# A change to a kernel

A Trainium2 kernel in raw Bass. Each change is traced through the code before it is run; then its result is given, and at the end why.

## The inputs

From the reference program:

~~~python
kernel_name = 'mk_xattn_ffn_d1_seqx_r8_1ece05'
~~~

The reference program's inputs, by name, type and shape:

~~~text
x: float32 [16, 256, 128]
ctx_768: float32 [16, 64, 96]
L0_xattn_Wq: float32 [128, 128]
L0_xattn_bq: float32 [128]
L0_xattn_Wk: float32 [96, 128]
L0_xattn_bk: float32 [128]
L0_xattn_Wv: float32 [96, 128]
L0_xattn_bv: float32 [128]
L0_xattn_Wo: float32 [128, 128]
L0_xattn_bo: float32 [128]
L0_ffn_gate_w: float32 [64, 128]
L0_ffn_gate_bias: float32 [64]
L0_ffn_eg_w: float32 [64, 64, 128]
L0_ffn_eu_w: float32 [64, 64, 128]
L0_ffn_ed_w: float32 [64, 128, 64]
L0_ffn_sg_w: float32 [128, 128]
L0_ffn_su_w: float32 [128, 128]
L0_ffn_sd_w: float32 [128, 128]
~~~

## The kernel

This version passes the check below. Parts that the changes do not touch are left out, as marked.

~~~python
from contextlib import ExitStack
import numpy as np
import concourse.bass as bass
from concourse import mybir
F32 = mybir.dt.float32
BF16 = mybir.dt.bfloat16
I32 = mybir.dt.int32
U32 = mybir.dt.uint32
ALU = mybir.AluOpType
ACT = mybir.ActivationFunctionType
AX = mybir.AxisListType
P = 128
B = 16
TPB = 2
TOK = TPB * P
KV = 64
D = 128
DC = 96
NH = 16
DH = D // NH
HP = NH // 2
VW = 2 * (DH + 1)
E = 64
INTER = 64
G = 8
TG = 4
TOPK = 6
QUAD = 4
SLOTS = 4
PAGES = E + B * TOK * TOPK // P
NQ = PAGES // QUAD
PC = D + 2
FILL = B * TOK * TOPK // P // B
FIRST_FILL = PAGES % FILL
FILLS_AHEAD = 1 + (E - FIRST_FILL) // FILL + 1
NO_CODE = 1000000
SCALE = 1.0 / float(np.sqrt(DH))
EPS = 1e-5
BIG = 3.0e38
TAKEN = -1.0e38
ROUTE_STEPS = 20
PLACE_STEPS = 21
NCONST = 9
MADE = 12
def build(nc, x, ctx_rows, wq, bq, wk, bk, wv, bv, wo, bo, gate_w, gate_bias, eg, eu, ed, sg, su, sd, out, pages, results):
    with ExitStack() as ctx:
        def sb(name, shape, dt=F32):
            return ctx.enter_context(nc.sbuf_tensor(name, shape, dt))
        def ps(name, cols):
            return ctx.enter_context(nc.psum_tensor(name, [P, cols], F32))
        def sem(name):
            return ctx.enter_context(nc.semaphore(name))
        bank_s = [ps(f"bank_s{j}", 1024) for j in range(TPB)]
        bank_q = ps("bank_q", 512)
# ... lines 55 to 68 left out
        before = sb("before", [P, P])
# ... lines 70 to 90 left out
        empty = sb("empty", [P, FILL, PC])
        ctx_s = sb("ctx_s", [P, DC])
        raw_w = sb("raw_w", [P, 6, P])
        st1 = sb("st1", [P, TPB, 6])
        mv1 = sb("mv1", [P, TPB, 2])
        ve1 = sb("ve1", [P, TPB])
        rstd1 = sb("rstd1", [P, TPB])
        st2 = sb("st2", [P, TPB, 6])
# ... lines 99 to 107 left out
        v_blk = sb("v_blk", [P, HP, VW])
# ... lines 109 to 157 left out
        ctx_in, raw_in, prefilled = sem("ctx_in"), sem("raw_in"), sem("prefilled")
# ... lines 159 to 161 left out
        st1_done, mv1_done, ve1_done, rstd1_done = sem("st1_done"), sem("mv1_done"), sem("ve1_done"), sem("rstd1_done")
        st2_done, mv2_done, ve2_done, rstd2_done = sem("st2_done"), sem("mv2_done"), sem("ve2_done"), sem("rstd2_done")
        xn_ready, xb_ready, xt_done, xts_ready = sem("xn_ready"), sem("xb_ready"), sem("xt_done"), sem("xts_ready")
        qkv_done, k_ready, q_ready = sem("qkv_done"), sem("k_ready"), sem("q_ready")
        kexp_ready, vblk_ready = sem("kexp_ready"), sem("vblk_ready")
        scores_done, mx_done, shifted, p_ready = sem("scores_done"), sem("mx_done"), sem("shifted"), sem("p_ready")
        pt_done, pt_ready, pv_done = sem("pt_done"), sem("pt_ready"), sem("pv_done")
# ... lines 169 to 171 left out
        logit_done, sig_ready, route, chosen_ready = sem("logit_done"), sem("sig_ready"), sem("route"), sem("chosen_ready")
        ranks_done, ranks_ready, placed = sem("ranks_done"), sem("ranks_ready"), sem("placed")
        payload_x, code_ready, spared = sem("payload_x"), sem("code_ready"), sem("spared")
        scattered = [sem(f"scattered{t}") for t in range(TPB)]
        wgu_done, wgu_ready, wd_done, wd_ready = sem("wgu_done"), sem("wgu_ready"), sem("wd_done"), sem("wd_ready")
        page_in = [sem(f"page_in{j}") for j in range(SLOTS)]
        y_out = [sem(f"y_out{j}") for j in range(SLOTS)]
# ... lines 179 to 188 left out
        ed_v = ed.rearrange("(w e) h i -> w h e i", e=4)
        fill_v = pages[FIRST_FILL * P:PAGES * P, :].rearrange("(k p r) c -> k p (r c)", p=P, r=FILL)
        quad_v = pages.rearrange("(q g p) c -> q p g c", g=QUAD, p=P)
        ys_v = results.rearrange("(t p k) h -> p t k h", p=P, k=TOPK)
        def line(ap):
            return ap.rearrange("(a n) -> a n", a=1)
        def col(ap):
            return ap.rearrange("(p a) -> p a", a=1)
        def stages(b):
            if not isinstance(b, int):
                return True, True, True, True, True
            return b + 2 < B, b + 1 < B, 0 <= b < B, 1 <= b <= B, 2 <= b
        def phase1(body):
            for b in range(-1, 3):
                body(b)
            return range(3, B - 2), range(B - 2, B + 2)
        block = ctx.enter_context(nc.Block())
        @block.sync
        def _(sp):
            def load_ctx(b):
                for half in range(2):
                    sp.dma_start(ctx_s[half * KV:(half + 1) * KV, :], ctx_rows[bass.ds(b, 1), :, :].rearrange(
                        "a s d -> (a s) d")).then_inc(ctx_in, 16)
            def load_raw(w):
                sp.dma_start(raw_w[:, 0:2, :], eg_v[bass.ds(w, 1), :, :, :].rearrange(
                    "a p j h -> (a p) j h")).then_inc(raw_in, 16)
                sp.dma_start(raw_w[:, 2:4, :], eu_v[bass.ds(w, 1), :, :, :].rearrange(
                    "a p j h -> (a p) j h")).then_inc(raw_in, 16)
                sp.dma_start(raw_w[:, 4:6, :].rearrange("p j (e i) -> p (j e) i", e=2), ed_v[
                    bass.ds(w, 1), :, :, :].rearrange("a h e i -> (a h) e i")).then_inc(raw_in, 16)
            def prefill(k):
                sp.dma_start(fill_v[bass.ds(k, 1), :, :].rearrange("k p c -> (k p) c"),
                             empty[:, :, :].rearrange("p r c -> p (r c)")).then_inc(prefilled, 16)
            sp.dma_start(xb[:, 0:TPB, :], x_v[:, 0:TPB, :]).then_inc(x_first, 16)
            load_ctx(0)
            for dst, src in ((wq_s, wq), (wk_s, wk), (wv_s, wv), (bq_s, col(bq)), (bk_s, col(bk)), (bv_s, col(bv)), (wo_s, wo)):
                sp.dma_start(dst[:, :], src).then_inc(const_in, 16)
            for dst, src, n in ((bo_s, bo, D), (gb_s, gate_bias, E)):
                sp.dma_start(dst[:, :], line(src).to_broadcast([P, n])).then_inc(const_in, 16)
            sp.dma_start(gw_raw[:, :], gate_w).then_inc(gate_in, 16)
            sp.dma_start(xb[:, TPB:, :], x_v[:, TPB:, :]).then_inc(x_rest, 16)
            sp.dma_start(raw_w[:, 0, :], sg).then_inc(raw_in, 16)
            sp.dma_start(raw_w[:, 2, :], su).then_inc(raw_in, 16)
            sp.dma_start(raw_w[:, 4, :], sd).then_inc(raw_in, 16)
            sp.wait_ge(empty_ready, 1)
            sp.dma_start(pages[0:FIRST_FILL * P, :].rearrange("(p r) c -> p (r c)", p=P),
                         empty[:, 0:FIRST_FILL, :].rearrange("p r c -> p (r c)")).then_inc(prefilled, 16)
            for k in range(FILLS_AHEAD - 1):
                sp.wait_ge(prefilled, 16 * (k + 1))
                prefill(k)
            with sp.Fori(0, B - 1) as b:
                sp.wait_ge(prefilled, 16 * (b + FILLS_AHEAD))
                prefill(b + (FILLS_AHEAD - 1))
                sp.wait_ge(xt_done, b + 1)
                load_ctx(b + 1)
                sp.wait_ge(wd_done, b + 1)
                load_raw(b)
            sp.wait_ge(wd_done, B)
            load_raw(B - 1)
            for t in range(TPB):
                sp.wait_ge(scattered[t], 16 * TOPK * B)
            def load_quads(i, first):
                for j in range(SLOTS):
                    q = i * SLOTS + j
                    if not first:
                        sp.wait_ge(code_ready, q - SLOTS + 1)
                    sp.dma_start(pg[j][:, :, :], quad_v[bass.ds(q, 1), :, :, :].rearrange(
                        "a p g c -> (a p) g c")).then_inc(page_in[j], 16)
            load_quads(0, True)
            with sp.Fori(1, NQ // SLOTS) as i:
                load_quads(i, False)
            for j in range(SLOTS):
                sp.wait_ge(y_out[j], 16 * QUAD * NQ // SLOTS)
            sp.wait_ge(gu_done, NQ)
            def load_results(i, first):
                for j in range(SLOTS):
                    n = i * SLOTS + j
                    if not first:
                        sp.wait_ge(summed, n - SLOTS + 1)
                    sp.dma_start(ys[j], ys_v[:, bass.ds(n * 2, 2), :, :]).then_inc(ys_in[j], 16)
            load_results(0, True)
            with sp.Fori(1, B // SLOTS) as i:
                load_results(i, False)
            sp.wait_ge(out_done, 16 * B)
        @block.gpsimd
        def _(pool):
            pool.memset(ident[:, :], 0.0).then_inc(zeroed, 1)
            pool.memset(v_blk[:, :, :], 0.0).then_inc(zeroed, 1)
            pool.memset(before[:, :], 1.0).then_inc(zeroed, 1)
            pool.memset(head_mask[:, :], 1.0).then_inc(zeroed, 1)
# ... lines 279 to 288 left out
            pool.affine_select(out=head_mask[:, :], in_=head_mask[:, :], compare_op=ALU.is_ge, fill=0.0, base=0,
                               pattern=[[-DH, NH]], channel_multiplier=1).then_inc(halved, 1)
            pool.wait_ge(halved, 1)
            pool.affine_select(out=head_mask[:, :], in_=head_mask[:, :], compare_op=ALU.is_ge, fill=0.0, base=DH - 1,
                               pattern=[[DH, NH]], channel_multiplier=-1).then_inc(made, 1)
            pool.iota(iota_e[:, :], [[1, E]], base=0, channel_multiplier=0,
                      allow_small_or_imprecise_dtypes=True).then_inc(made, 1)
# ... lines 296 to 300 left out
            def rstd(n, mv_done, ve_done, rstd_done, mv, ve, r):
                pool.wait_ge(mv_done, TPB * (n + 1))
                pool.tensor_tensor(ve[:, :], mv[:, :, 1], eps_s[:, :], ALU.add).then_inc(ve_done, 1)
                pool.wait_ge(ve_done, n + 1)
                pool.tensor_tensor(r[:, :], ve[:, :], minus_half[:, :], ALU.pow).then_inc(rstd_done, 1)
            def add_biases(n):
                pool.wait_ge(xn_ready, TPB * (n + 1))
                xt = xb[:, bass.ds(TPB * n, TPB), :]
                pool.tensor_tensor(xt, xt, bias_s[:, :].unsqueeze(1).to_broadcast([P, TPB, D]), ALU.add).then_inc(xb_ready, 1)
            def expand_k(n):
                pool.wait_ge(k_ready, n + 1)
                pool.tensor_tensor(k_exp[:, :, :], k_t[:, :].unsqueeze(1).to_broadcast([P, NH, KV]),
                                   head_mask[:, :].unsqueeze(2).to_broadcast([P, NH, KV]),
                                   ALU.mult).then_inc(kexp_ready, 1)
            def wait_payload(n, t):
                if t == 0:
                    pool.wait_ge(spared, n)
                pool.wait_ge(placed, PLACE_STEPS * (TPB * n + t + 1))
                pool.wait_ge(payload_x, TPB * n + t + 1)
                pool.wait_ge(prefilled, 16 * (n + FILLS_AHEAD))
            def scatter(t):
                for k in range(TOPK):
                    pool.indirect_dma_start(out=pages[:, :], out_offset=bass.IndirectOffsetOnAxis(
                        ap=place_i[t][:, k:k + 1], axis=0), in_=payload[t][:, k, :], in_offset=None,
                        bounds_check=PAGES * P - 1, oob_is_err=False).then_inc(scattered[t], 16)
            def body(b):
                s0, s1, s2, s3, s4 = stages(b)
                if s0:
                    rstd(b + 2, mv1_done, ve1_done, rstd1_done, mv1, ve1, rstd1)
                if s3:
                    rstd(b - 1, mv2_done, ve2_done, rstd2_done, mv2, ve2, rstd2)
                if s1:
                    expand_k(b + 1)
                if s4:
                    wait_payload(b - 2, 0)
                    pool.tensor_tensor(spare[:, :], zeros[:, 0:1], zeros[:, 0:1], ALU.add).then_inc(spared, 1)
                    scatter(0)
                    wait_payload(b - 2, 1)
                if s1:
                    if isinstance(b, int) and b == -1:
                        pool.wait_ge(bias_ready, 1)
                    add_biases(b + 1)
                if s4:
                    scatter(1)
            rstd(0, mv1_done, ve1_done, rstd1_done, mv1, ve1, rstd1)
            loop, last = phase1(body)
            with pool.Fori(loop.start, loop.stop) as b:
                body(b)
            for b in last:
                body(b)
            def quads(i):
                for j in range(SLOTS):
                    q = i * SLOTS + j
                    pool.wait_ge(code_ready, q + 1)
                    pool.wait_ge(y_ready, q + 1)
                    pool.wait_ge(spared, q + B)
                    pool.tensor_tensor(spare[:, :], zeros[:, 0:1], zeros[:, 0:1], ALU.add).then_inc(spared, 1)
                    for g in range(QUAD):
                        pool.indirect_dma_start(out=results[:, :], out_offset=bass.IndirectOffsetOnAxis(
                            ap=codes[j][:, g:g + 1], axis=0), in_=y_s[j][:, g, :], in_offset=None,
                            bounds_check=B * TOK * TOPK - 1, oob_is_err=False).then_inc(y_out[j], 16)
            with pool.Fori(0, NQ // SLOTS) as i:
                quads(i)
        @block.scalar
        def _(act):
            def copy(dst, src):
                return act.activation(dst, src, ACT.Copy)
            def transposed_x(n):
                act.wait_ge(xt_done, n + 1)
                copy(xn_t[:, :], bank_q[:, 0:TOK]).then_inc(xts_ready, 1)
                copy(ctx_t[:, :], bank_q[0:DC, TOK:TOK + P]).then_inc(xts_ready, 1)
            def evacuate_qk(n):
                act.wait_ge(qkv_done, n + 1)
                act.activation(k_t[:, :], bank_q[:, TOK:TOK + KV], ACT.Identity, bias=bk_s[:, 0:1]).then_inc(k_ready, 1)
                act.activation(q_t[:, :], bank_q[:, 0:TOK], ACT.Identity, bias=bqs_s[:, 0:1], scale=SCALE).then_inc(q_ready, 1)
            def v_blocks(n):
                act.wait_ge(qkv_done, n + 1)
                act.wait_ge(pv_done, n)
                for h in range(2):
                    rows = slice(h * KV, (h + 1) * KV)
                    copy(v_blk[rows, :, h * (DH + 1):h * (DH + 1) + DH],
                         bank_q[rows, TOK + KV:TOK + KV + D].rearrange("p (a h d) -> p a h d", h=2, d=DH)[:, :, h, :]).then_inc(
                             vblk_ready, 1)
            def transposed_x2(n):
                act.wait_ge(x2t_done, n + 1)
                copy(x2_t[:, :], bank_r[:, 0:TOK]).then_inc(x2t_ready, 1)
                copy(x_all[:, bass.ds(n * TOK, TOK)], bank_r[:, 0:TOK]).then_inc(x2t_ready, 1)
            def exps(b, j):
                act.wait_ge(shifted, TPB * b + j + 1)
                act.activation(p_s[:, j, :], p_s[:, j, :], ACT.Exp).then_inc(p_ready, 1)
            def copy_pt(b, j):
                act.wait_ge(pt_done, TPB * b + j + 1)
                copy(p_t[:, j, :], bank_s[j][:, :]).then_inc(pt_ready, 1)
            def sigmoid_exp(n):
                act.wait_ge(logit_done, n + 1)
                act.activation(sig[:, :, :].rearrange("p t e -> p (t e)"), bank_r[:, TOK:TOK + TPB * E], ACT.Exp,
                               scale=-1.0).then_inc(sig_ready, 1)
            def copy_ranks(n):
                act.wait_ge(ranks_done, n + 1)
                act.wait_ge(placed, PLACE_STEPS * TPB * n)
                copy(ranks[:, :, :, :].rearrange("p a t e -> p (a t e)"), bank_r[:, 0:TOK]).then_inc(ranks_ready, 1)
            def fill_payload(n, t):
                act.wait_ge(xn2_ready, TPB * n + t + 1)
                act.wait_ge(scattered[t], 16 * TOPK * n)
                copy(payload[t][:, :, 0:D], xn2[:, t, :].unsqueeze(1).to_broadcast([P, TOPK, D])).then_inc(payload_x, 1)
            def gate_up_weights(w):
                act.wait_ge(wgu_done, w + 2)
                copy(w_gu[:, bass.ds(4 * w, 4), :].rearrange("p e (u i) -> p u e i", u=2),
                     bank_w[:, :].rearrange("p (u e i) -> p u e i", u=2, e=4)).then_inc(wgu_ready, 1)
            def down_weights(w):
                act.wait_ge(wd_done, w + 2)
                for a in range(2):
                    copy(w_d[:, bass.ds(4 * w, 4), :].rearrange("p (j a) h -> p j a h", a=2)[:, :, a, :],
                         bank_w[a * INTER:(a + 1) * INTER, 0:2 * P].rearrange("p (j h) -> p j h", j=2)).then_inc(wd_ready, 1)
            def body(b):
                s0, s1, s2, s3, s4 = stages(b)
                if s4:
                    fill_payload(b - 2, 0)
                if s2:
                    exps(b, 0)
                if s4:
                    fill_payload(b - 2, 1)
                if s1:
                    transposed_x(b + 1)
                if s2:
                    exps(b, 1)
                    copy_pt(b, 0)
                if s1:
                    evacuate_qk(b + 1)
                if s3:
                    transposed_x2(b - 1)
                if s2:
                    copy_pt(b, 1)
                if s3:
                    sigmoid_exp(b - 1)
                if s2:
                    gate_up_weights(b)
                if s2:
                    down_weights(b)
                if s1:
                    v_blocks(b + 1)
                if s2:
                    act.wait_ge(ot_done, b + 1)
                    copy(o_t[:, :], bank_o[:, 0:TOK]).then_inc(ot_ready, 1)
                if s3:
                    copy_ranks(b - 1)
            act.wait_ge(gwt_done, 1)
            copy(gw_t[:, :], bank_r[:, 0:E]).then_inc(gwt_ready, 1)
            act.wait_ge(dve_made, 4)
            act.wait_ge(const_in, 16 * NCONST)
            act.wait_ge(wgu_done, 1)
            copy(sg_t[:, :], bank_w[:, 0:P]).then_inc(wgu_ready, 1)
            copy(su_t[:, :], bank_w[:, P:2 * P]).then_inc(wgu_ready, 1)
            act.wait_ge(wd_done, 1)
            copy(sd_t[:, :], bank_w[:, 0:P]).then_inc(wd_ready, 2)
            loop, last = phase1(body)
            with act.Fori(loop.start, loop.stop) as b:
                body(b)
            for b in last:
                body(b)
            def page_x(q, j):
                act.wait_ge(pxt_done, q + 1)
                copy(pxt[j % 2][:, :], xt_ps[j % 2]).then_inc(pxt_ready, 1)
            def quads(i, first, last):
                for j in range(SLOTS):
                    q = i * SLOTS + j
                    act.wait_ge(gu_done, q + 1)
                    if not (first and j == 0):
                        act.wait_ge(h_ready, q)
                    act.activation(s_act[:, :, :], gu_ps[j % 2].rearrange("p (g u i) -> p g u i", g=QUAD, u=2)[:, :, 0, :],
# ... lines 471 to 474 left out
                    if j + 1 < SLOTS:
                        page_x(q + 1, j + 1)
                    elif not last:
                        page_x(q + 1, 0)
                    act.wait_ge(y_done, q + 1)
                    if not first:
                        act.wait_ge(y_out[j], 16 * QUAD * i)
                    copy(y_s[j][:, :, :].rearrange("p g h -> p (g h)"), bank_o[:, :]).then_inc(y_ready, 1)
            page_x(0, 0)
            quads(0, True, False)
            with act.Fori(1, NQ // SLOTS - 1) as i:
                quads(i, False, False)
            quads(NQ // SLOTS - 1, False, True)
            def store(n):
                act.wait_ge(summed, n + 1)
                act.dma_start(out_v[:, bass.ds(n * TPB, TPB), :], xb[:, bass.ds(n * TPB, TPB), :]).then_inc(out_done, 16)
            with act.Fori(0, B) as n:
                store(n)
        @block.vector
        def _(dve):
            dve.memset(empty[:, :, :], 0.0).then_inc(empty_zeroed, 1)
            dve.wait_ge(empty_zeroed, 1)
            dve.memset(empty[:, :, D:D + 1].bitcast(I32), NO_CODE).then_inc(empty_ready, 1)
            dve.wait_ge(made, MADE)
            dve.memset(v_blk[0:KV, :, DH:DH + 1], 1.0).then_inc(dve_made, 1)
            dve.memset(v_blk[KV:P, :, VW - 1:VW], 1.0).then_inc(dve_made, 1)
            dve.memset(fill[:, :], 0.0)
            dve.memset(ones_h[:, :], 1.0)
            dve.memset(next_page[1][:, :], float(E)).then_inc(dve_made, 1)
            def x_tile(i):
                return xb[:, bass.ds(i, 1), :].rearrange("p t h -> p (t h)")
            def stats(n, st, st_done):
                for t in range(TPB):
                    dve.bn_stats(st[:, t, :], x_tile(TPB * n + t)).then_inc(st_done, 1)
            def aggregate(st, mv, mv_done):
                for t in range(TPB):
                    dve.bn_aggr(mv[:, t, :], st[:, t, :]).then_inc(mv_done, 1)
            def normalize(n, dst, mv, r, r_done, ready):
                dve.wait_ge(r_done, n + 1)
                for t in range(TPB):
                    dve.tensor_scalar(dst[:, t, :], x_tile(TPB * n + t), mv[:, t, 0:1], r[:, t:t + 1],
                                      ALU.subtract, ALU.mult).then_inc(ready, 1)
            def maxima(b, j):
                dve.wait_ge(scores_done, TPB * b + j + 1)
                dve.tensor_reduce(mx[:, j, :], bank_s[j][:, :].rearrange("p (h k) -> p h k", k=KV), AX.X,
                                  ALU.max).then_inc(mx_done, 1)
            def shift(b, j):
                dve.wait_ge(mx_done, TPB * b + j + 1)
                dve.tensor_tensor(p_s[:, j, :].rearrange("p (h k) -> p h k", k=KV),
                                  bank_s[j][:, :].rearrange("p (h k) -> p h k", k=KV),
                                  mx[:, j, :].unsqueeze(2).to_broadcast([P, NH, KV]), ALU.subtract).then_inc(shifted, 1)
            def routing(n, between):
                at = [0]
                def chained(ins):
                    at[0] += 1
                    ins.then_inc(route, 1)
                def settle():
                    dve.wait_ge(route, n * ROUTE_STEPS + at[0])
                def settle_between():
                    settle()
                    if between:
                        between.pop(0)()
                flat = lambda t: t[:, :, :].rearrange("p t e -> p (t e)")
                dve.wait_ge(sig_ready, n + 1)
                chained(dve.tensor_scalar(flat(sig), flat(sig), 1.0, None, ALU.add))
                settle()
                chained(dve.reciprocal(flat(score), flat(sig)))
                settle()
                chained(dve.tensor_tensor(score[:, :, :], score[:, :, :], gb_s[:, :].unsqueeze(1).to_broadcast([P, TPB, E]), ALU.add))
                settle_between()
                chained(dve.tensor_reduce(grp[:, :, 0:G], score[:, :, :].rearrange("p t (g e) -> p t g e", g=G), AX.X, ALU.max))
                settle_between()
                for t in range(TPB):
                    chained(dve.max(grp_top[:, t, :], grp[:, t, :]))
                settle_between()
                for t in range(TPB):
                    chained(dve.match_replace(grp_rep[:, t, :], grp_top[:, t, :], grp[:, t, :], -BIG))
                settle()
                for t in range(TPB):
                    chained(dve.scalar_tensor_tensor(
                        out=msk[:, t, 0:E].rearrange("p (g e) -> p g e", g=G),
                        in0=grp_rep[:, t, 0:G].unsqueeze(2).to_broadcast([P, G, E // G]), scalar=TAKEN,
                        in1=score[:, t, :].rearrange("p (g e) -> p g e", g=G), op0=ALU.is_lt, op1=ALU.mult))
                settle_between()
                for t in range(TPB):
                    chained(dve.max(top[:, t, :], msk[:, t, :]))
                settle_between()
                for t in range(TPB):
                    chained(dve.match_replace(msk_rep[:, t, :], top[:, t, :], msk[:, t, :], -BIG))
                    chained(dve.max_index(top_at[:, t, :], top[:, t, :], msk[:, t, :]))
                chained(dve.tensor_reduce(wsum[:, :], top[:, :, 8 - TOPK:8], AX.X, ALU.add))
                settle()
                dve.tensor_scalar(chosen[:, :, :], msk_rep[:, :, 0:E], TAKEN, None, ALU.is_lt).then_inc(chosen_ready, 1)
                chained(dve.tensor_scalar(wsum[:, :], wsum[:, :], 1e-8, None, ALU.add))
                settle_between()
                dve.wait_ge(route, n * ROUTE_STEPS + at[0])
                chained(dve.reciprocal(wsum[:, :], wsum[:, :]))
                settle_between()
                dve.wait_ge(route, n * ROUTE_STEPS + at[0])
                chained(dve.tensor_tensor(w_all[:, bass.ds(TPB * n, TPB), :], top[:, :, 8 - TOPK:8],
                                          wsum[:, :].unsqueeze(2).to_broadcast([P, TPB, TOPK]), ALU.mult))
                assert at[0] == ROUTE_STEPS
            def place_steps(n, t):
                at = [0]
                def chained(ins):
                    at[0] += 1
                    ins.then_inc(placed, 1)
                def settle():
                    dve.wait_ge(placed, PLACE_STEPS * (TPB * n + t) + at[0])
                def ranks_in_page():
                    dve.wait_ge(ranks_ready, n + 1)
                    settle()
                    chained(dve.tensor_tensor(rank[:, :], ranks[:, 0, t, :], fill[:, :], ALU.add))
                    chained(dve.tensor_tensor(filled_to[:, :], ranks[:, 1, t, :], fill[:, :], ALU.add))
                def open_pages():
                    settle()
                    dve.wait_ge(scattered[t], 16 * TOPK * n)
                    chained(dve.tensor_scalar(opens[:, :], filled_to[:, :], float(P), None, ALU.is_gt))
                    chained(dve.tensor_copy(payload[t][:, :, D + 1].bitcast(U32), top_at[:, t, 8 - TOPK:8]))
                    chained(dve.tensor_copy(expert_f[t][:, :], top_at[:, t, 8 - TOPK:8]))
                    code = payload[t][:, :, D].bitcast(I32)
                    chained(dve.tensor_scalar(code, code, TOK * TOPK, None, ALU.add))
                def number_pages():
                    settle()
                    chained(dve.tensor_tensor_scan(next_page[t][:, :], opens[:, :], zeros[:, :], next_page[1 - t][:, E - 1:E],
                                                   ALU.add, ALU.add))
                    chained(dve.scalar_tensor_tensor(out=fill[:, :], in0=opens[:, :], scalar=-float(P), in1=filled_to[:, :],
                                                     op0=ALU.mult, op1=ALU.add))
                    chained(dve.scalar_tensor_tensor(out=row[:, :], in0=rank[:, :], scalar=-2.0 * P, in1=base2[:, :],
                                                     op0=ALU.add, op1=ALU.add))
                def jumps():
                    settle()
                    chained(dve.scalar_tensor_tensor(out=jump[:, :], in0=next_page[t][:, :], scalar=float(P), in1=base2[:, :],
                                                     op0=ALU.mult, op1=ALU.subtract))
                def apply_jumps():
                    settle()
                    chained(dve.scalar_tensor_tensor(out=jumped[:, :], in0=rank[:, :], scalar=float(P), in1=jump[:, :],
                                                     op0=ALU.is_ge, op1=ALU.mult))
                    chained(dve.scalar_tensor_tensor(out=move[:, :], in0=jump[:, :], scalar=float(P), in1=opens[:, :],
                                                     op0=ALU.add, op1=ALU.mult))
                def rows():
                    settle()
                    chained(dve.tensor_tensor(row[:, :], row[:, :], jumped[:, :], ALU.add))
                    chained(dve.tensor_tensor(base2[:, :], base2[:, :], move[:, :], ALU.add))
                def pick():
                    settle()
                    for k in range(TOPK):
                        chained(dve.scalar_tensor_tensor(out=picked[:, k, :], in0=iota_e[:, :],
                                                             scalar=expert_f[t][:, k:k + 1], in1=row[:, :],
                                                             op0=ALU.is_equal, op1=ALU.mult, accum_out=place[t][:, k:k + 1]))
                def to_int():
                    settle()
                    chained(dve.tensor_copy(place_i[t][:, :], place[t][:, :]))
                    assert at[0] == PLACE_STEPS
                return [ranks_in_page, open_pages, number_pages, jumps, apply_jumps, rows, pick, to_int]
            def divide_by_sum(b):
                pv = bank_o[:, 0:TPB * HP * VW].rearrange("p (h e) -> p h e", e=DH + 1)
                dve.wait_ge(pv_done, b + 1)
                dve.reciprocal(rsum[:, :], pv[:, :, DH]).then_inc(rsum_done, 1)
                dve.wait_ge(rsum_done, b + 1)
                dve.tensor_tensor(o_s[:, :, :], pv[:, :, 0:DH], rsum[:, :].unsqueeze(2).to_broadcast([P, TPB * NH, DH]),
                                  ALU.mult).then_inc(o_ready, 1)
            def body(b):
                s0, s1, s2, s3, s4 = stages(b)
                if s1:
                    dve.wait_ge(xt_done, b + 1)
                    normalize(b + 1, xn, mv1, rstd1, rstd1_done, xn_ready)
                if s3:
                    dve.wait_ge(x2_done, b)
                    stats(b - 1, st2, st2_done)
                if s0:
                    stats(b + 2, st1, st1_done)
                    dve.wait_ge(st1_done, TPB * (b + 3))
                    dve.wait_ge(xn_ready, TPB * (b + 2))
                if s3:
                    dve.wait_ge(st2_done, TPB * b)
                if s2:
                    maxima(b, 0)
                if s3:
                    aggregate(st2, mv2, mv2_done)
                if s0:
                    aggregate(st1, mv1, mv1_done)
                if s2:
                    shift(b, 0)
                    maxima(b, 1)
                    shift(b, 1)
                if s3:
                    dve.wait_ge(payload_x, TPB * (b - 1))
                    dve.wait_ge(x2t_done, b - 1)
                    normalize(b - 1, xn2, mv2, rstd2, rstd2_done, xn2_ready)
                if s4:
                    for step in place_steps(b - 2, 0):
                        step()
                steps = place_steps(b - 2, 1) if s4 else []
                for step in steps[:3]:
                    step()
                steps = steps[3:]
                if s2:
                    steps.insert(min(3, len(steps)), lambda: divide_by_sum(b))
                if s3:
                    routing(b - 1, steps)
                for step in steps:
                    step()
                if s2:
                    dve.wait_ge(wo_done, b + 1)
                    dve.wait_ge(xb_ready, b + 1)
                    xt = xb[:, bass.ds(TPB * b, TPB), :]
                    dve.tensor_tensor(xt, bank_o[:, TOK:2 * TOK].rearrange("p (t h) -> p t h", h=D), xt,
                                      ALU.add).then_inc(x2_done, 1)
            dve.wait_ge(x_first, 16)
            stats(0, st1, st1_done)
            dve.wait_ge(st1_done, TPB)
            aggregate(st1, mv1, mv1_done)
            dve.tensor_copy(before_h[:, :], before[:, :])
            dve.wait_ge(const_in, 16 * NCONST)
            dve.tensor_scalar(bqs_s[:, :], bq_s[:, :], SCALE, None, ALU.mult).then_inc(dve_made, 1)
            dve.tensor_scalar(bv_rep[:, :], wo_s[:, :], 0.0, bv_s[:, 0:1], ALU.mult, ALU.add).then_inc(bvrep_ready, 1)
            dve.wait_ge(bias_done, 1)
            dve.tensor_tensor(bias_s[:, :], bank_o[:, 0:D], bo_s[:, :], ALU.add).then_inc(bias_ready, 1)
            dve.wait_ge(x_rest, 16)
            loop, last = phase1(body)
            with dve.Fori(loop.start, loop.stop) as b:
                body(b)
            for b in last:
                body(b)
            def quads(i, first):
                for j in range(SLOTS):
                    q = i * SLOTS + j
                    dve.wait_ge(act_ready, q + 1)
                    dve.tensor_tensor(h_s[j % 2][:, :, :], gu_ps[j % 2].rearrange("p (g u i) -> p g u i", g=QUAD, u=2)[:, :, 1, :],
                                      s_act[:, :, :], ALU.mult).then_inc(h_ready, 1)
                    if not first:
                        dve.wait_ge(y_out[j], 16 * QUAD * i)
                    dve.tensor_copy(codes[j][:, :], pg[j][:, :, D].bitcast(I32)).then_inc(code_ready, 1)
# ... lines 709 to 713 left out
                    for a in range(2):
                        last = dve.tensor_copy(h_t[j % 2][:, :, :].rearrange("p (g a) t -> p g a t", a=2)[:, :, a, :],
                                               bank_q[a * INTER:(a + 1) * INTER, 0:QUAD // 2 * P].rearrange(
                                                   "p (g t) -> p g t", t=P))
                    last.then_inc(ht_ready, 1)
                dve.wait_ge(sh_done, i + 1)
                xt = xb[:, bass.ds(TPB * i, TPB), :]
                dve.tensor_tensor(xt, bank_w[:, 0:TOK].rearrange("p (t h) -> p t h", h=D), xt, ALU.add).then_inc(sh_added, 1)
            quads(0, True)
            with dve.Fori(1, NQ // SLOTS) as i:
                quads(i, False)
            dve.wait_ge(sh_added, B)
# ... lines 726 to 743 left out
        def _(pe):
            def transposes(outs, ins, done):
                for o, i in zip(outs, ins):
                    k = i.shape[0]
                    last = pe.transpose(o, i, ident[0:k, 0:k])
                last.then_inc(done, 1)
            def mm(dst, w, v):
                return pe.matmul(dst, w, v, start=True, stop=True)
            def transpose_x(n):
                pe.wait_ge(xn_ready, TPB * (n + 1))
                pe.wait_ge(ctx_in, 32 * (n + 1))
                pe.wait_ge(q_ready, n)
                pe.wait_ge(vblk_ready, 2 * n)
                transposes([bank_q[:, t * P:(t + 1) * P] for t in range(TPB)] + [bank_q[0:DC, TOK:TOK + P]],
                           [xn[:, t, :] for t in range(TPB)] + [ctx_s[:, :]], xt_done)
            def project(n):
                pe.wait_ge(xts_ready, 2 * (n + 1))
                mm(bank_q[:, 0:TOK], wq_s[:, :], xn_t[:, :])
                mm(bank_q[:, TOK:TOK + KV], wk_s[:, :], ctx_t[:, 0:KV])
                mm(bank_q[:, TOK + KV:TOK + KV + D], ctx_t[:, :], wv_s[:, :]).then_inc(qkv_done, 1)
            def transpose_x2(n):
                pe.wait_ge(xn2_ready, TPB * (n + 1))
                pe.wait_ge(ranks_ready, n)
                transposes([bank_r[:, t * P:(t + 1) * P] for t in range(TPB)], [xn2[:, t, :] for t in range(TPB)], x2t_done)
            def logits(n):
                pe.wait_ge(x2t_ready, 2 * (n + 1))
                for t in range(TPB):
                    last = mm(bank_r[:, TOK + t * E:TOK + (t + 1) * E], x2_t[:, t * P:(t + 1) * P], gw_t[:, :])
                last.then_inc(logit_done, 1)
            def count_choosers(n):
                pe.wait_ge(chosen_ready, n + 1)
                m = chosen[:, :, :].rearrange("p t e -> p (t e)")
                mm(bank_r[:, 0:TPB * E], before_h[:, :], m)
                mm(bank_r[:, TPB * E:2 * TPB * E], ones_h[:, :], m).then_inc(ranks_done, 1)
            def gate_up_weights(w, slots):
                pe.wait_ge(raw_in, 48 * (w + 1))
                pe.wait_ge(wd_ready, 2 * w)
                transposes([bank_w[:, i * P:(i + 1) * P] for i in range(len(slots))], [raw_w[:, s, :] for s in slots], wgu_done)
            def down_weights(w):
                pe.wait_ge(wgu_ready, w + 2)
                transposes([bank_w[:, i * P:(i + 1) * P] for i in range(2)], [raw_w[:, 4 + i, :] for i in range(2)], wd_done)
            def scores(b):
                pe.wait_ge(q_ready, b + 1)
                pe.wait_ge(kexp_ready, b + 1)
                for j in range(TPB):
                    pe.wait_ge(pt_ready, TPB * b)
                    for half in range(2):
                        last = mm(bank_s[j][:, half * 512:(half + 1) * 512], q_t[:, j * P:(j + 1) * P],
                                  k_exp[:, half * HP:(half + 1) * HP, :].rearrange("p h k -> p (h k)"))
                    last.then_inc(scores_done, 1)
            def transpose_p(b, j):
                pe.wait_ge(p_ready, TPB * b + j + 1)
                transposes([bank_s[j][:, a * P:(a + 1) * P] for a in range(HP)],
                           [p_s[:, j, a * P:(a + 1) * P] for a in range(HP)], pt_done)
            def values(b, j):
                pe.wait_ge(pt_ready, TPB * b + j + 1)
                for a in range(HP):
                    at = (j * HP + a) * VW
                    last = mm(bank_o[:, at:at + VW], p_t[:, j, a * P:(a + 1) * P], v_blk[:, a, :])
                return last
            def body(b):
                s0, s1, s2, s3, s4 = stages(b)
                if s1:
                    transpose_x(b + 1)
                if s2:
                    transpose_p(b, 0)
                if s1:
                    project(b + 1)
                if s2:
                    transpose_p(b, 1)
                if s3:
                    transpose_x2(b - 1)
                if s2:
                    gate_up_weights(b + 1, (0, 1, 2, 3))
                    pe.wait_ge(vblk_ready, 2 * (b + 1))
                    pe.wait_ge(x2_done, b)
                    values(b, 0)
                if s3:
                    logits(b - 1)
                if s2:
                    values(b, 1).then_inc(pv_done, 1)
                    down_weights(b + 1)
                if s1:
                    scores(b + 1)
                if s2:
                    pe.wait_ge(o_ready, b + 1)
                    o_flat = o_s[:, :, :].rearrange("p h d -> p (h d)")
                    transposes([bank_o[:, t * P:(t + 1) * P] for t in range(TPB)],
                               [o_flat[:, t * P:(t + 1) * P] for t in range(TPB)], ot_done)
                    pe.wait_ge(ot_ready, b + 1)
                    for t in range(TPB):
                        last = mm(bank_o[:, TOK + t * D:TOK + (t + 1) * D], o_t[:, t * P:(t + 1) * P], wo_s[:, :])
                    last.then_inc(wo_done, 1)
                if s3:
                    count_choosers(b - 1)
            pe.wait_ge(made, MADE)
# ... lines 840 to 844 left out
            pe.wait_ge(wgu_ready, 2)
            transposes([bank_w[:, 0:P]], [raw_w[:, 4, :]], wd_done)
            pe.wait_ge(gwt_ready, 1)
            pe.wait_ge(bias_ready, 1)
            loop, last = phase1(body)
            with pe.Fori(loop.start, loop.stop) as b:
                body(b)
            for b in last:
                body(b)
            def page_x(i, j):
                pe.wait_ge(page_in[j], 16 * (i + 1))
                transposes([xt_ps[j % 2][:, g * P:(g + 1) * P] for g in range(QUAD)], [pg[j][:, g, 0:D] for g in range(QUAD)],
                           pxt_done)
            def experts(j):
                return [nc.values_load(pg[j][0:1, g, D + 1:D + 2].bitcast(I32), engines=(mybir.EngineType.PE,), min_val=0,
                                       max_val=E - 1, skip_runtime_bounds_check_because="max_index over E experts wrote it")
                        for g in range(QUAD)]
            def gate_up(q, j, e):
                pe.wait_ge(pxt_ready, q + 1)
                for g in range(QUAD):
                    last = mm(gu_ps[j % 2][:, g * P:(g + 1) * P], pxt[j % 2][:, g * P:(g + 1) * P],
                              w_gu[:, bass.ds(e[g], 1), :].rearrange("p e i -> p (e i)"))
                last.then_inc(gu_done, 1)
            def transpose_h(q, j, first):
                pe.wait_ge(h_ready, q + 1)
                if not first:
                    pe.wait_ge(ht_ready, q)
                transposes([bank_q[:, g * P:(g + 1) * P] for g in range(QUAD // 2)],
                           [h_s[j % 2][:, 2 * g:2 * g + 2, :].rearrange("p g i -> p (g i)") for g in range(QUAD // 2)], ht_done)
            def down(q, j, e, first):
                pe.wait_ge(ht_ready, q + 1)
                if not first:
                    pe.wait_ge(y_ready, q)
                for g in range(QUAD):
                    last = mm(bank_o[:, g * D:(g + 1) * D], h_t[j % 2][:, g, :],
                              w_d[:, bass.ds(e[g], 1), :].rearrange("p e h -> p (e h)"))
                last.then_inc(y_done, 1)
# ... lines 882 to 915 left out
INPUTS = ["x", "ctx_768", "L0_xattn_Wq", "L0_xattn_bq", "L0_xattn_Wk", "L0_xattn_bk", "L0_xattn_Wv", "L0_xattn_bv",
          "L0_xattn_Wo", "L0_xattn_bo", "L0_ffn_gate_w", "L0_ffn_gate_bias", "L0_ffn_eg_w", "L0_ffn_eu_w",
          "L0_ffn_ed_w", "L0_ffn_sg_w", "L0_ffn_su_w", "L0_ffn_sd_w"]
def kernel(**inputs):
# ... lines 920 to 923 left out
    for name in INPUTS:
        a = np.ascontiguousarray(inputs[name])
        arrays[f"in_{name}"] = a
        args.append(nc.dram_tensor(f"in_{name}", a.shape, mybir.dt.from_np(a.dtype), kind="ExternalInput").ap())
    args.append(nc.dram_tensor("out_x", (B, TOK, D), F32, kind="ExternalOutput").ap())
    args.append(nc.dram_tensor("pages", (PAGES * P, PC), F32, kind="Internal").ap())
    args.append(nc.dram_tensor("results", (B * TOK * TOPK, D), F32, kind="Internal").ap())
# ... lines 931 to 933 left out
~~~

## The check

Each version is built for the chip and then run in the instruction-level simulator with its race detector on. The run must end, and the outputs must be finite and agree with the reference within bounds. A version can fail by a data race, a semaphore race, a deadlock, NaN or inf, wrong values, a read of memory that it has not written, or a refusal by the build. The simulator fills memory that was never written with NaN and refuses most reads of bytes that still belong to an earlier tile.

## Change 1, to the kernel above

~~~diff
--- before.py
+++ after.py
@@ -201,7 +201,7 @@
         def phase1(body):
             for b in range(-1, 3):
                 body(b)
-            return range(3, B - 2), range(B - 2, B + 2)
+            return range(3, B - 3), range(B - 3, B + 2)
         block = ctx.enter_context(nc.Block())
         @block.sync
         def _(sp):
@@ -217,8 +217,14 @@
                 sp.dma_start(raw_w[:, 4:6, :].rearrange("p j (e i) -> p (j e) i", e=2), ed_v[
                     bass.ds(w, 1), :, :, :].rearrange("a h e i -> (a h) e i")).then_inc(raw_in, 16)
             def prefill(k):
+                sp.wait_ge(prefilled, 16 * (k + 1))
                 sp.dma_start(fill_v[bass.ds(k, 1), :, :].rearrange("k p c -> (k p) c"),
                              empty[:, :, :].rearrange("p r c -> p (r c)")).then_inc(prefilled, 16)
+            def load_batch(b):
+                sp.wait_ge(xt_done, b + 1)
+                load_ctx(b + 1)
+                sp.wait_ge(wd_done, b + 1)
+                load_raw(b)
             sp.dma_start(xb[:, 0:TPB, :], x_v[:, 0:TPB, :]).then_inc(x_first, 16)
             load_ctx(0)
             for dst, src in ((wq_s, wq), (wk_s, wk), (wv_s, wv), (bq_s, col(bq)), (bk_s, col(bk)), (bv_s, col(bv)), (wo_s, wo)):
@@ -233,16 +239,13 @@
             sp.wait_ge(empty_ready, 1)
             sp.dma_start(pages[0:FIRST_FILL * P, :].rearrange("(p r) c -> p (r c)", p=P),
                          empty[:, 0:FIRST_FILL, :].rearrange("p r c -> p (r c)")).then_inc(prefilled, 16)
-            for k in range(FILLS_AHEAD - 1):
-                sp.wait_ge(prefilled, 16 * (k + 1))
-                prefill(k)
-            with sp.Fori(0, B - 1) as b:
-                sp.wait_ge(prefilled, 16 * (b + FILLS_AHEAD))
-                prefill(b + (FILLS_AHEAD - 1))
-                sp.wait_ge(xt_done, b + 1)
-                load_ctx(b + 1)
-                sp.wait_ge(wd_done, b + 1)
-                load_raw(b)
+            for b in range(2):
+                load_batch(b)
+                for k in range(4):
+                    prefill(4 * b + k)
+            with sp.Fori(2, B - 1) as b:
+                load_batch(b)
+                prefill(b + 6)
             sp.wait_ge(wd_done, B)
             load_raw(B - 1)
             for t in range(TPB):
@@ -373,14 +376,6 @@
                 act.wait_ge(qkv_done, n + 1)
                 act.activation(k_t[:, :], bank_q[:, TOK:TOK + KV], ACT.Identity, bias=bk_s[:, 0:1]).then_inc(k_ready, 1)
                 act.activation(q_t[:, :], bank_q[:, 0:TOK], ACT.Identity, bias=bqs_s[:, 0:1], scale=SCALE).then_inc(q_ready, 1)
-            def v_blocks(n):
-                act.wait_ge(qkv_done, n + 1)
-                act.wait_ge(pv_done, n)
-                for h in range(2):
-                    rows = slice(h * KV, (h + 1) * KV)
-                    copy(v_blk[rows, :, h * (DH + 1):h * (DH + 1) + DH],
-                         bank_q[rows, TOK + KV:TOK + KV + D].rearrange("p (a h d) -> p a h d", h=2, d=DH)[:, :, h, :]).then_inc(
-                             vblk_ready, 1)
             def transposed_x2(n):
                 act.wait_ge(x2t_done, n + 1)
                 copy(x2_t[:, :], bank_r[:, 0:TOK]).then_inc(x2t_ready, 1)
@@ -418,12 +413,13 @@
                     fill_payload(b - 2, 0)
                 if s2:
                     exps(b, 0)
+                if s1:
+                    transposed_x(b + 1)
+                if s2:
+                    exps(b, 1)
                 if s4:
                     fill_payload(b - 2, 1)
-                if s1:
-                    transposed_x(b + 1)
-                if s2:
-                    exps(b, 1)
+                if s2:
                     copy_pt(b, 0)
                 if s1:
                     evacuate_qk(b + 1)
@@ -437,8 +433,6 @@
                     gate_up_weights(b)
                 if s2:
                     down_weights(b)
-                if s1:
-                    v_blocks(b + 1)
                 if s2:
                     act.wait_ge(ot_done, b + 1)
                     copy(o_t[:, :], bank_o[:, 0:TOK]).then_inc(ot_ready, 1)
@@ -503,9 +497,8 @@
             dve.memset(next_page[1][:, :], float(E)).then_inc(dve_made, 1)
             def x_tile(i):
                 return xb[:, bass.ds(i, 1), :].rearrange("p t h -> p (t h)")
-            def stats(n, st, st_done):
-                for t in range(TPB):
-                    dve.bn_stats(st[:, t, :], x_tile(TPB * n + t)).then_inc(st_done, 1)
+            def stats(n, t, st, st_done):
+                dve.bn_stats(st[:, t, :], x_tile(TPB * n + t)).then_inc(st_done, 1)
             def aggregate(st, mv, mv_done):
                 for t in range(TPB):
                     dve.bn_aggr(mv[:, t, :], st[:, t, :]).then_inc(mv_done, 1)
@@ -541,7 +534,7 @@
                 chained(dve.reciprocal(flat(score), flat(sig)))
                 settle()
                 chained(dve.tensor_tensor(score[:, :, :], score[:, :, :], gb_s[:, :].unsqueeze(1).to_broadcast([P, TPB, E]), ALU.add))
-                settle_between()
+                settle()
                 chained(dve.tensor_reduce(grp[:, :, 0:G], score[:, :, :].rearrange("p t (g e) -> p t g e", g=G), AX.X, ALU.max))
                 settle_between()
                 for t in range(TPB):
@@ -566,11 +559,9 @@
                 settle()
                 dve.tensor_scalar(chosen[:, :, :], msk_rep[:, :, 0:E], TAKEN, None, ALU.is_lt).then_inc(chosen_ready, 1)
                 chained(dve.tensor_scalar(wsum[:, :], wsum[:, :], 1e-8, None, ALU.add))
-                settle_between()
-                dve.wait_ge(route, n * ROUTE_STEPS + at[0])
+                settle()
                 chained(dve.reciprocal(wsum[:, :], wsum[:, :]))
-                settle_between()
-                dve.wait_ge(route, n * ROUTE_STEPS + at[0])
+                settle()
                 chained(dve.tensor_tensor(w_all[:, bass.ds(TPB * n, TPB), :], top[:, :, 8 - TOPK:8],
                                           wsum[:, :].unsqueeze(2).to_broadcast([P, TPB, TOPK]), ALU.mult))
                 assert at[0] == ROUTE_STEPS
@@ -627,6 +618,14 @@
                     chained(dve.tensor_copy(place_i[t][:, :], place[t][:, :]))
                     assert at[0] == PLACE_STEPS
                 return [ranks_in_page, open_pages, number_pages, jumps, apply_jumps, rows, pick, to_int]
+            def v_blocks(n):
+                dve.wait_ge(q_ready, n + 1)
+                dve.wait_ge(pv_done, n)
+                for h in range(2):
+                    rows = slice(h * KV, (h + 1) * KV)
+                    dve.tensor_copy(v_blk[rows, :, h * (DH + 1):h * (DH + 1) + DH],
+                                    bank_q[rows, TOK + KV:TOK + KV + D].rearrange("p (a h d) -> p a h d", h=2, d=DH)[
+                                        :, :, h, :]).then_inc(vblk_ready, 1)
             def divide_by_sum(b):
                 pv = bank_o[:, 0:TPB * HP * VW].rearrange("p (h e) -> p h e", e=DH + 1)
                 dve.wait_ge(pv_done, b + 1)
@@ -641,9 +640,9 @@
                     normalize(b + 1, xn, mv1, rstd1, rstd1_done, xn_ready)
                 if s3:
                     dve.wait_ge(x2_done, b)
-                    stats(b - 1, st2, st2_done)
+                    for t in range(TPB):
+                        stats(b - 1, t, st2, st2_done)
                 if s0:
-                    stats(b + 2, st1, st1_done)
                     dve.wait_ge(st1_done, TPB * (b + 3))
                     dve.wait_ge(xn_ready, TPB * (b + 2))
                 if s3:
@@ -665,15 +664,21 @@
                 if s4:
                     for step in place_steps(b - 2, 0):
                         step()
-                steps = place_steps(b - 2, 1) if s4 else []
-                for step in steps[:3]:
-                    step()
-                steps = steps[3:]
-                if s2:
-                    steps.insert(min(3, len(steps)), lambda: divide_by_sum(b))
-                if s3:
-                    routing(b - 1, steps)
-                for step in steps:
+                    for step in place_steps(b - 2, 1):
+                        step()
+                between = []
+                if not isinstance(b, int) or b + 3 < B:
+                    def first_stats():
+                        dve.wait_ge(mv1_done, TPB * (b + 3))
+                        stats(b + 3, 0, st1, st1_done)
+                    between += [first_stats, lambda: stats(b + 3, 1, st1, st1_done)]
+                if s2:
+                    between += [lambda: divide_by_sum(b)]
+                if s1:
+                    between += [lambda: v_blocks(b + 1)]
+                if s3:
+                    routing(b - 1, between)
+                for step in between:
                     step()
                 if s2:
                     dve.wait_ge(wo_done, b + 1)
@@ -682,7 +687,8 @@
                     dve.tensor_tensor(xt, bank_o[:, TOK:2 * TOK].rearrange("p (t h) -> p t h", h=D), xt,
                                       ALU.add).then_inc(x2_done, 1)
             dve.wait_ge(x_first, 16)
-            stats(0, st1, st1_done)
+            for t in range(TPB):
+                stats(0, t, st1, st1_done)
             dve.wait_ge(st1_done, TPB)
             aggregate(st1, mv1, mv1_done)
             dve.tensor_copy(before_h[:, :], before[:, :])
@@ -692,6 +698,9 @@
             dve.wait_ge(bias_done, 1)
             dve.tensor_tensor(bias_s[:, :], bank_o[:, 0:D], bo_s[:, :], ALU.add).then_inc(bias_ready, 1)
             dve.wait_ge(x_rest, 16)
+            dve.wait_ge(mv1_done, TPB)
+            for t in range(TPB):
+                stats(1, t, st1, st1_done)
             loop, last = phase1(body)
             with dve.Fori(loop.start, loop.stop) as b:
                 body(b)
@@ -815,12 +824,12 @@
                     transpose_x2(b - 1)
                 if s2:
                     gate_up_weights(b + 1, (0, 1, 2, 3))
+                if s3:
+                    logits(b - 1)
+                if s2:
                     pe.wait_ge(vblk_ready, 2 * (b + 1))
                     pe.wait_ge(x2_done, b)
                     values(b, 0)
-                if s3:
-                    logits(b - 1)
-                if s2:
                     values(b, 1).then_inc(pv_done, 1)
                     down_weights(b + 1)
                 if s1:
~~~

### Trace

1. Hunks in the diff's order.
 - `phase1`: loop `range(3, 13)`, tail `range(13, 18)`, on four engines.
 - SP: `prefill` gains its own `prefilled` wait; new `load_batch`; two unrolled trips with four fills each, then `Fori(2, B - 1)`. Touches `pages`, `ctx_s`, `raw_w`.
 - ACT: `v_blocks` leaves; `fill_payload(b-2, 1)` moves behind `exps(b, 1)`.
 - DVE: `stats` takes `t`. `routing` has four `settle_between` slots. `v_blocks` arrives, reading `bank_q` and writing `v_blk`. `stats(b+3)` replaces `stats(b+2)`, `place_steps(b-2, 1)` runs whole before routing, and the prelude adds `stats(1)`.
 - PE: `logits(b-1)` goes ahead of `values(b, 0)`.

2. Loop split. The new stage is guarded by `b + 3 < B` when b is an int. A register b lies in 3..12, so b+3 is at most 15 and no tile beyond xb's batch 15 is read. At b=13 the guard is false. All of s0..s4 hold for 3..12 (b+2 is at most 14, b-2 at least 1). The split is consistent.

3. Fill count. FILL = 12, PAGES = 256, FIRST_FILL = 4, FILLS_AHEAD = 7. The fills after the first are (256-4)/12 = 21, so k = 0..20. New order: b=0 gives 0..3, b=1 gives 4..7, and b=2..14 gives `prefill(b + 6)` = 8..20. Every k occurs once. `prefill(k)` waits for 16*(k+1), the total of all earlier fills, so only one is in flight and partial increments cannot mix. The final value is 352; the pool's largest wait, n=15, is 16*22 = 352.

4. Can the later fills block the scatters for ever? Scatter n needs fills up to k = n+5. For n=0 that is k=5, issued after `load_batch(1)`, which waits for xt_done 2 and wd_done 2. PE gives both in body 0, while scatter 0 belongs to body 2. For n=8, k=13 comes after `load_batch(7)`, which needs xt_done 8 and wd_done 8: both arrive by body 6. For n=15, k=20 comes after `load_batch(14)`, complete in body 13. No cycle. `load_raw(0)` precedes the first four fills, so body 0's `raw_in` 96 does not wait on them.

5. `ctx_s` and `raw_w` reuse: `load_ctx(b+1)` still follows xt_done b+1 and `load_raw(b)` still follows wd_done b+1, the transposes of the old contents. Closed.

6. `fill_payload(b-2, 1)` behind `exps(b, 1)`: the latter waits for shifted 2b+2. DVE issues both shifts before `dve.wait_ge(payload_x, TPB * (b - 1))`, so the two engines do not cross. That wait also keeps the new xn2 from overwriting what the fill reads. `transposed_x(b+1)` needs PE's transpose_x(b+1), whose DVE inputs are normalize at the top of body b and v_blocks(b) of body b-1. Closed.

7. `v_blocks` on DVE, source. Project's last matmul increments qkv_done; ACT waits for it, reads `bank_q` for k and q, then increments q_ready. DVE waits for `q_ready, n + 1`. The Trainium skill's PSUM page says two engines on one bank and quadrant collide, reads included. Here ACT's queue is strict FIFO by that page, and q_ready sits on its last read of that bank. The next writer, `transpose_x(n+1)`, waits for q_ready n+1 and vblk_ready 2(n+1). ACT's next reads follow xt_done. No overlap. Moving the wait from qkv_done to q_ready is what separates ACT and DVE.

8. `v_blocks`, destination. For h=0 the columns are 0..7 on partitions 0..63; for h=1, 9..16 on 64..127; the ones are in columns 8 and 17, written by DVE itself after `made`. WAR: `pv_done, n` means values(n-1, 1) is complete, and PE matmuls complete in order. RAW: PE waits for `vblk_ready, 2 * (b + 1)`, two increments per batch. DVE reads PSUM and writes SBUF legally; both operands are [64, 8, 8].

9. Did ACT depend on the lost `pv_done` wait? copy_pt waits for pt_done, which comes later on PE than values(b-1). evacuate_qk(n) overwrites k_t and q_t after qkv_done, behind scores(n-1), which waited for kexp_ready n. o_t is behind ot_done. Nothing is lost.

10. Statistics one batch earlier. Prelude: aggregate(0) gives mv1_done 2, the wait for 2, then stats(1) after x_rest. Body -1 waits for st1_done 4, aggregates batch 1 (mv1_done 4), then `first_stats` waits for 2*2 = 4 and writes batch 2. Body 5 waits for st1_done 16 (batches 0..7), aggregates 7, then waits for mv1_done 16 and writes 8. Body 12 writes 15; body 13 waits for st1_done 32 and aggregates it. The st1 overwrite is always behind its aggregate. The stats read xb batch b+3, while pool adds biases to b+1 at most. mv1 and rstd1 remain guarded by xn_ready 2(b+2), which follows rstd1_done through normalize.

11. Routing slots. After the change `settle_between` stands after the group reduce, group max, mask and top max: four, and `between` has at most four entries. Each settles before the inserted step, so the following routing instruction has its input. The two plain settles before the reciprocal and the final multiply keep the same count. at[0] stays 20. Where s3 is false and `between` has entries (b = -1, 0), the trailing loop runs the entries; at b=15 only divide_by_sum remains, and it is popped.

12. Place steps whole before routing: t=1's first settle waits for 21*(2n+1), and n=0 gives 21, exactly t=0's chain. top_at is read before routing(b-1) overwrites it. The waits on scattered[t] at 96*n refer to pool work of body b-1, which needs only DVE work of body b-1. Closed.

13. `logits` ahead of the `x2_done` wait: is sig now overwritten while routing(b-2) reads it? logits(b-1) follows x2t_ready, which follows transpose_x2, which waits for xn2_ready 2b; that normalize sits in DVE body b, after all of routing(b-2), whose sig read is settled by later route waits. bank_r's logit columns have been read by ACT before that too. Values then run together: values(b, 0) still waits for x2_done b before touching `bank_o`, and divide_by_sum waits for pv_done.

14. Cycle check for body b: DVE routing waits for sig_ready; ACT reaches sigmoid_exp after copy_pt(b, 1), and PE reaches logits without any new DVE step of this body beyond the xn2 normalize. The third slot waits for pv_done b+1, supplied by values with v_blocks(b) from body b-1. The fourth waits for q_ready b+2, earlier on ACT than sigmoid_exp. All supplied.

15. Weighing: counts, WARs and the engine cycle all close. The riskiest new access is DVE's read of `bank_q` in `v_blocks`, closed by `dve.wait_ge(q_ready, n + 1)` and PE's `vblk_ready, 2 * n` wait. The forecast is a pass.

Verdict before the run: it passes the check (chance of passing: 90 in 100).

### Result

The version passed the check.

## Why change 1 passed

A near version failed with a data race:

~~~text
PsumBankConflict: PSUM bank conflict (core 0): DVE READ(bank_q) and the earlier Activation READ(bank_q) both use PSUM bank 4, partitions 0-31, and nothing orders them: the earlier instruction is Activation instruction #8 and engine DVE is only synchronized with Activation instructions through #6.
Prior Instruction I-765 : ACT Activation out=[dt.float32@q_t_set:[[256, 128], [1, 256]]] in=[dt.float32@bank_q_set:[[512, 128], [1, 256]], dt.float32@bqs_s_set:[[1, 128], [1, 1]], 0.35355339059327373, 0] func=ActivationFunctionType.Identity  update:S[q_ready]++1
[cut]
~~~

From that version to this one (the hunks that bear on the fault; 9 others are left out):

~~~diff
--- before.py
+++ after.py
@@ -620,5 +620,5 @@
                 return [ranks_in_page, open_pages, number_pages, jumps, apply_jumps, rows, pick, to_int]
             def v_blocks(n):
-                dve.wait_ge(qkv_done, n + 1)
+                dve.wait_ge(q_ready, n + 1)
                 dve.wait_ge(pv_done, n)
                 for h in range(2):
~~~

The easiest place to break was `v_blocks`, which moved from ACT to DVE. On ACT its read of `bank_q` followed `evacuate_qk` on the same strict FIFO queue. On DVE only a semaphore can place it after those two ACT reads.

`bank_q` has 512 fp32 columns, one 2 KiB bank. The Trainium skill's PSUM page counts reads by two different engines in one bank and quadrant as a collision even at disjoint columns. That is the deciding rule, and the message applies it too.

The near version waited `dve.wait_ge(qkv_done, n + 1)`, which orders DVE only behind PE's project. By the printed code, ACT's activations start with gate, sg, su and sd copies (#1 to #4), then the xn_t and ctx_t copies (#5, #6), k_t (#7) and q_t (#8). PE waited for `xts_ready` before projecting, so qkv_done covers through #6, as the message states. Its prior instruction, I-765, writes q_t and updates q_ready: #8.

The passing line `dve.wait_ge(q_ready, n + 1)` waits for that last ACT read, and FIFO order puts k_t before it. The next PE write is held by `pe.wait_ge(q_ready, n)` and `pe.wait_ge(vblk_ready, 2 * n)`. The moved statistics are held by `dve.wait_ge(mv1_done, TPB * (b + 3))`.

On a chip. No chip run of this version is shown, and a pass in the simulator leaves that open.

The trace in hindsight. The forecast was right. Step 7 decided it: it names the ACT-DVE read collision and the change of wait that removes it, as the near version's message confirms.

Two steps overstate. Step 12 says the pool work "needs only DVE work of body b-1"; that work also waits for `k_ready` and `payload_x` from ACT and `prefilled` from SP. Step 14 says PE reaches logits without any new DVE step "beyond the xn2 normalize"; PE also needs normalize(b+1) and both shifts of body b. All three precede routing on DVE, so no cycle follows.

The pass settles the fill counts, the st1 reuse and the cycle check for the simulator. The lines that step 7 rests on are printed; the allocations of `xb` and `bank_r`, which steps 2 and 13 rely on, are among the left-out lines.

To carry over. When a PSUM read moves to another engine, check that its wait covers the old engine's last read in the same bank and quadrant, not just the matmul that wrote the data.
